# A change to a kernel

A Trainium2 kernel in raw Bass. Each change is traced through the code before it is run; then its result is given, and at the end why.

## The inputs

From the reference program:

~~~python
kernel_name = 'mk_seq_preln_d2_jaxref_r8_9b059a'
~~~

The reference program's inputs, by name, type and shape:

~~~text
L0_attn_x: bfloat16 [1, 2048, 256]
L0_attn_W_qkv: bfloat16 [256, 768]
L0_attn_b_qkv: bfloat16 [768]
L0_attn_W_out: bfloat16 [256, 256]
L0_attn_b_out: bfloat16 [256]
L0_ffn_router_w: float32 [2048, 256]
L0_ffn_router_b: float32 [2048]
L0_ffn_expert_w: float32 [8, 256, 256]
L0_ffn_expert_b: float32 [8, 256]
L1_attn_d_kv_w: float32 [64, 256]
L1_attn_d_kv_b: float32 [64]
L1_attn_u_k_w: float32 [2048, 64]
L1_attn_u_k_b: float32 [2048]
L1_attn_u_v_w: float32 [2048, 64]
L1_attn_u_v_b: float32 [2048]
L1_attn_d_q_w: float32 [64, 256]
L1_attn_d_q_b: float32 [64]
L1_attn_u_q_w: float32 [2048, 64]
L1_attn_u_q_b: float32 [2048]
L1_attn_qr_w: float32 [1024, 64]
L1_attn_qr_b: float32 [1024]
L1_attn_out_w: float32 [256, 2048]
L1_attn_out_b: float32 [256]
L1_ffn_SU_ug: float32 [256]
L1_ffn_SU_dp: float32 [1024]
L1_ffn_Wscale_ug: float32 [2048]
L1_ffn_Wscale_dp: float32 [256]
L1_ffn_W_up: float32 [1024, 256]
L1_ffn_W_gate: float32 [1024, 256]
L1_ffn_W_down: float32 [256, 1024]
~~~

## The kernel

This version passes the check below. Parts that the changes do not touch are left out, as marked.

~~~python
from contextlib import ExitStack
import concourse.bass as bass
import numpy as np
from concourse import mybir
F32 = mybir.dt.float32
BF16 = mybir.dt.bfloat16
F16 = mybir.dt.float16
F32R = mybir.dt.float32r
ACT = mybir.ActivationFunctionType
ALU = mybir.AluOpType
AX_X = mybir.AxisListType.X
P = 128
BANK = 512
# ... lines 14 to 17 left out
        self.sem, self.n = sem, 0
# ... lines 19 to 28 left out
def decoder_two_layers(nc, x_in, wq0, bq0, wk0, bk0, wv, bv, wout, bout, rwT, ewT, eb3, c_pick,
# ... lines 30 to 32 left out
    T, D = x_in.shape[1], x_in.shape[2]
    NT, KD, NB = T // P, D // P, T // BANK
    NH, HD = 16, 16
    E, O = 8, D
    EO = E * O
    C, DH = 64, 128
# ... lines 39 to 42 left out
    def sb(ctx, name, shape, dt=F32, side=None):
        return ctx.enter_context(nc.sbuf_tensor(name, shape, dt, side=side))
    def sem(name):
        return top.enter_context(nc.semaphore(name))
# ... lines 47 to 51 left out
    psS, psT, psO, psP, psTb = eight_banks(eight, 0)
# ... lines 53 to 61 left out
    def norm_vector(tiles, x, h, var_ready, root_ready, rows_ready):
# ... lines 63 to 71 left out
        dve.tensor_scalar(rstd[:, :], mv[:, :, 1], EPS, None, ALU.add).then_inc(var_ready, 1)
# ... lines 73 to 75 left out
        for t in range(NT):
            dve.tensor_scalar(h[:, t, :], x[:, t, :], mv[:, t, 0:1], rstd[:, t:t + 1],
                              ALU.subtract, ALU.mult).then_inc(rows_ready, 1)
# ... lines 79 to 85 left out
    def turn_tensor(h, idn, dt, rows_ready, turned, by_vector, by_scalar):
        per = 4 if dt == F32 else 8
        groups = turn_jobs(per)
        for g, group in enumerate(groups):
            bank = psT[g % 2][:, :] if dt == F32 else psTb[g % 2]
# ... lines 91 to 98 left out
    def turn_vector(hT, dt, turned, by_vector):
        per = 4 if dt == F32 else 8
        for g, group in enumerate(turn_jobs(per)):
            bank = psT[g % 2][:, :] if dt == F32 else psTb[g % 2]
            t, k = group[0]
            if g % 2 == 0:
                dve.wait_ge(turned, g + 1)
                dve.tensor_copy(hT[:, k, t * P:(t + per) * P], bank[:, 0:per * P]).then_inc(by_vector, 1)
    def turn_scalar(hT, dt, turned, by_scalar):
        per = 4 if dt == F32 else 8
        for g, group in enumerate(turn_jobs(per)):
            bank = psT[g % 2][:, :] if dt == F32 else psTb[g % 2]
            t, k = group[0]
            if g % 2 == 1:
                act.wait_ge(turned, g + 1)
                act.copy(hT[:, k, t * P:(t + per) * P], bank[:, 0:per * P]).then_inc(by_scalar, 1)
# ... lines 115 to 123 left out
    def first_attention():
# ... lines 125 to 134 left out
        PAIRS, W = NH // 2, HD + 1
# ... lines 136 to 156 left out
        M = ExitStack()
# ... lines 158 to 160 left out
        sums = sb(M, "sums", [P, 2, NT, W])
# ... lines 162 to 259 left out
        def tensor():
            turn_tensor(hA, identb[:, :], BF16, rows_ready, turned, by_vector, by_scalar)
            for (kind, *at), n in walked(order):
# ... lines 263 to 274 left out
                elif kind == "project":
# ... lines 276 to 280 left out
                    for t in (2 * g, 2 * g + 1):
                        cols = slice((t % 2) * D, (t % 2 + 1) * D)
# ... lines 283 to 287 left out
                elif kind == "max":
                    pair, c, r, h, j = at
                    w = BANK if j < c else (r + 1) * P
                    bank = psT[n["max"] % 2]
# ... lines 292 to 300 left out
                elif kind == "shift":
# ... lines 302 to 306 left out
                    pe.transpose(psP[:, :].bitcast(BF16)[:, 0:P], nmp[:, :], identb[:, :]).then_inc(shift_turned, 1)
                elif kind == "exp":
# ... lines 309 to 315 left out
                    for m, off, r in pieces:
                        w = BANK - r * P
                        bank = psS[:, x * BANK + off - first:x * BANK + off - first + w]
# ... lines 319 to 341 left out
                elif kind == "end":
# ... lines 343 to 357 left out
                    for g, bank in enumerate((psP, psT[1])):
                        if c:
                            pe.wait_ge(out_taken, 2 * (c - 1) + g + 1)
                        for a in range(2):
                            t = 4 * c + 2 * g + a
                            cols = slice(a * D, (a + 1) * D)
# ... lines 364 to 368 left out
        def vector():
# ... lines 370 to 378 left out
            for g in range(2):
# ... lines 380 to 388 left out
                dve.tensor_scalar(rstd[:, halves[g]], mv[:, halves[g], 1], EPS, None, ALU.add).then_inc(var_ready, 1)
            for g in range(2):
# ... lines 391 to 393 left out
                for t in range(g * HT, (g + 1) * HT):
                    dve.tensor_scalar(hA[:, t, :], x1[:, t, :], mv[:, t, 0:1], rstd[:, t:t + 1],
                                      ALU.subtract, ALU.mult).then_inc(rows_ready, 1)
# ... lines 397 to 401 left out
            for (kind, *at), n in walked(order):
# ... lines 403 to 416 left out
                elif kind == "shift":
# ... lines 418 to 421 left out
                    dve.tensor_copy(nmT[:, c % 2, :], psP[:, :].bitcast(BF16)[:, 0:P]).then_inc(shift_taken, 1)
# ... lines 423 to 425 left out
                elif kind == "norm":
# ... lines 427 to 431 left out
                    dve.reciprocal(rs[:, h, some], sums[:, h, some, HD]).then_inc(dve_step.sem, 1)
# ... lines 433 to 435 left out
                elif kind == "end":
# ... lines 437 to 440 left out
                    for g, bank in enumerate((psP, psT[1])):
                        two = slice(4 * c + 2 * g, 4 * c + 2 * g + 2)
                        dve.wait_ge(out_ready, 2 * c + g + 1)
                        dve.tensor_tensor(x1[:, two, :], bank[:, :].rearrange("p (a n) -> p a n", a=2), x1[:, two, :],
                                          ALU.add).then_inc(out_taken, 1)
# ... lines 446 to 450 left out
        def scalar():
            rows = x_in[0].rearrange("(t p) d -> p t d", p=P)
            act.dma_start(x1[:, HT:NT, :], rows[:, HT:NT, :]).then_inc(x_loaded[1], 16)
# ... lines 454 to 467 left out
            for (kind, *at), n in walked(order):
# ... lines 469 to 476 left out
                elif kind == "part":
                    part, = at
                    rows = [slice(0, 96)] if part == 0 else [slice(32 * q, 32 * q + 32) for q in range(part, 3)]
# ... lines 480 to 505 left out
                elif kind == "exp":
# ... lines 507 to 514 left out
                    act.activation(PT[:, h, first:first + width], psS[:, x * BANK:x * BANK + width], ACT.Exp).then_inc(exp_done, 1)
                elif kind == "take":
# ... lines 517 to 520 left out
                    act.copy(sums[:, h, 4 * c:4 * c + 4, :], psO[:, 0:4 * W].rearrange("p (r w) -> p r w", w=W)).then_inc(pv_taken, 1)
        def gpsimd():
            for (kind, *at), n in walked(order):
# ... lines 524 to 540 left out
                elif kind == "halve":
                    what, = at
                    if what == 0:
                        pool.wait_ge(cast_e, 1)
                        pool.tensor_tensor(ew2[1][:, :, :], ef[:, :, :], ew2[0][:, :, :].bitcast(F32), ALU.subtract).then_inc(halved, 1)
                    else:
                        pool.wait_ge(cast_r, 1)
                        pool.tensor_tensor(rw2[1][:, :, :], rf[:, :, :], rw2[0][:, :, :].bitcast(F32), ALU.subtract).then_inc(halved, 1)
                    pool.wait_ge(halved, what + 1)
                elif kind == "part":
# ... lines 551 to 553 left out
                    rows = slice(0, 96) if part == 0 else slice(64, 96)
                    pool.wait_ge(cast_b, (1, 3)[part])
                    pool.tensor_tensor(bf[rows, :], bf[rows, :], b3[rows, :], ALU.subtract).then_inc(rested_b, 1)
# ... lines 557 to 611 left out
    latent, rotary = slice(C, 2 * C), slice(0, C)
    def load_second_weights():
# ... lines 614 to 622 left out
        for rows in (rotary, latent):
            for r, src in enumerate((qr1T, qr2T)):
                sp.dma_start(qr_s[r][rows, :, :], src).then_inc(second_loaded, 16)
            for r, src in enumerate((br1, br2)):
                sp.dma_start(br_s[r][rows, :], src).then_inc(second_loaded, 16)
            sp.dma_start(trig[rows, :, :], c_trig.rearrange("r p n -> p r n")).then_inc(second_loaded, 16)
    load_second_weights()
    def mixture():
# ... lines 631 to 667 left out
        def bank(t, j):
# ... lines 669 to 673 left out
        def tensor():
# ... lines 675 to 681 left out
            def logits(t):
                for j in range(4):
                    if t >= 2:
                        pe.wait_ge((combined, scaled_ready)[j // 2], 4 * (t - 2) + 2 * (j % 2) + 2)
                    products(bank(t, j), t, rw2, 0, slice(j * BANK, (j + 1) * BANK)).then_inc(logit_ready, 1)
# ... lines 687 to 697 left out
            def experts(t):
                for j in range(4):
                    pe.wait_ge(weighed, E * t + 2 * j + 2)
                    products(bank(t, j), t, ew2, 1, slice(j * BANK, (j + 1) * BANK)).then_inc(expert_ready, 1)
# ... lines 702 to 708 left out
        def vector():
# ... lines 710 to 716 left out
            dve.tensor_scalar(rstd[:, :], mv[:, :, 1], EPS, None, ALU.add).then_inc(var_ready, 1)
# ... lines 718 to 720 left out
            for t in range(NT):
                dve.tensor_scalar(hB[:, t, :], x1[:, t, :], mv[:, t, 0:1], rstd[:, t:t + 1],
                                  ALU.subtract, ALU.mult).then_inc(rows_ready, 1)
# ... lines 724 to 741 left out
            def best_two(t):
# ... lines 743 to 748 left out
                dve.tensor_tensor(behind[:, :], second[:, :], best[:, :], ALU.subtract).then_inc(behind_ready, 1)
# ... lines 750 to 752 left out
            def add_log(t):
# ... lines 754 to 756 left out
                dve.tensor_tensor(lse[:, :], best[:, :], log[:, :], ALU.add).then_inc(lse_ready, 1)
            def low(t):
                dve.wait_ge(lse_ready, t + 1)
                dve.wait_ge(high_ready, t + 1)
                dve.tensor_tensor(lse_lo[:, :], lse[:, :], lse_hi[:, :].bitcast(F32), ALU.subtract).then_inc(low_ready, 1)
            def combine(t):
                dve.wait_ge(weighed, E * t + E // 2)
                for e in range(E // 2):
# ... lines 765 to 769 left out
                    dve.scalar_tensor_tensor(out=x2[:, t, :], in0=expert(t, e), scalar=csum[:, t % 2, e:e + 1], in1=prev,
                                             op0=ALU.mult, op1=ALU.add).then_inc(combined, 1)
# ... lines 772 to 837 left out
        def gpsimd():
            for t in range(NT):
                pool.wait_ge(scaled_ready, 4 * t + 4)
                pool.tensor_tensor(scaled[:, 0:2, :], scaled[:, 0:2, :], scaled[:, 2:4, :], ALU.add).then_inc(added, 1)
                pool.wait_ge(added, 3 * t + 1)
                pool.tensor_tensor(scaled[:, 0, :], scaled[:, 0, :], scaled[:, 1, :], ALU.add).then_inc(added, 1)
                pool.wait_ge(added, 3 * t + 2)
                pool.wait_ge(combined, 4 * t + 4)
                pool.tensor_tensor(x2[:, t, :], x2[:, t, :], scaled[:, 0, :], ALU.add).then_inc(added, 1)
# ... lines 847 to 854 left out
        psS, psT, psO, psP, psTb = eight_banks(eight, 2)
# ... lines 856 to 875 left out
    def second_attention():
# ... lines 877 to 881 left out
        lat_hi = sb(L, "lat_hi", [P, T], F32R)
        lat_lo = sb(L, "lat_lo", [P, T], F32R)
        qr_hi = [sb(L, f"qr_hi{r}", [P, NH, C], F32R) for r in range(2)]
        qr_lo = [sb(L, f"qr_lo{r}", [P, NH, C], F32R) for r in range(2)]
        k_hi, k_lo = [], []
# ... lines 887 to 896 left out
        br = [sb(L, f"br{r}", [P, NH]) for r in range(2)]
        bias_row = sb(L, "bias_row", [P, D])
        wr_hi = [sb(L, f"wr_hi{r}", [P, P], F32R) for r in range(2)]
        wr_lo = [sb(L, f"wr_lo{r}", [P, P], F32R) for r in range(2)]
        HB = 2 * BANK
        eight.close()
        banks = ExitStack()
        psS = banks.enter_context(nc.psum_tensor("psS6", [P, 3, HB], F32))
        psO = banks.enter_context(nc.psum_tensor("psOb", [P, BANK], F32))
        psP = banks.enter_context(nc.psum_tensor("psPb", [P, BANK], F32))
        def prepare():
# ... lines 908 to 919 left out
            six = [psS[:, b // 2, b % 2 * BANK:(b % 2 + 1) * BANK] for b in range(6)]
# ... lines 921 to 929 left out
            def tensor():
# ... lines 931 to 944 left out
                for h in range(NH):
                    pe.matmul(psP[:, 0:D], buv_s[:, h:h + 1].broadcast_to([P, P]), outw_s[:, h, :],
                              start=(h == 0), stop=(h == NH - 1))
                for h in range(NH):
                    ins = pe.matmul(psP[0:C, D + h:D + h + 1], uk_s[:, h, :], bq_s[:, h:h + 1], start=True, stop=True)
                ins.then_inc(small_ready, 1)
                def turn(j):
                    for k in range(KD):
                        bank = six[2 * (j % 2) + k]
# ... lines 954 to 957 left out
                        for m in range(PER):
                            t = PER * j + m
                            pe.wait_ge((rows_v, rows_a)[t % 2], t // 2 + 1)
                            ins = pe.transpose(bank[:, m * P:(m + 1) * P], hC[:, t, k * P:(k + 1) * P], ident[:, :])
# ... lines 962 to 975 left out
                for j in range(NB):
                    if j + 1 < NB:
# ... lines 978 to 981 left out
                for g in range(NB):
# ... lines 983 to 986 left out
            def vector():
                dve.memset(scale_col[rotary, :], -SCALE)
                dve.memset(scale_col[latent, :], 1.0).then_inc(scale_ready, 1)
# ... lines 990 to 997 left out
                dve.tensor_scalar(rstd[:, :], mv[:, :, 1], EPS, None, ALU.add).then_inc(var_ready, 1)
# ... lines 999 to 1003 left out
                for t in range(0, NT, 2):
                    dve.tensor_scalar(hC[:, t, :], x2[:, t, :], mv[:, t, 0:1], rstd[:, t:t + 1],
                                      ALU.subtract, ALU.mult).then_inc(rows_v, 1)
                def fold_rest(g):
                    heads = slice(1 + 8 * g, 9 + 8 * g)
                    dve.wait_ge(fold_high, g + 1)
                    dve.scalar_tensor_tensor(out=fold_lo[:, heads, :], in0=six[4 + g][0:C, :].rearrange("p (h c) -> p h c", c=C),
                                             scalar=-SCALE, in1=fold_hi[:, heads, :].bitcast(F32), op0=ALU.mult,
                                             op1=ALU.subtract).then_inc(fold_low, 1)
# ... lines 1013 to 1015 left out
                def latent_rest(j):
                    cols = slice(j * BANK, (j + 1) * BANK)
                    dve.wait_ge(lat_kv, j + 1)
                    dve.scalar_tensor_tensor(out=lat_lo[:, cols], in0=six[4 + j % 2], scalar=blat_s[:, 0:1],
                                             in1=lat_hi[:, cols].bitcast(F32), op0=ALU.add, op1=ALU.subtract).then_inc(lat_low, 1)
                    dve.tensor_reduce(top_kv[latent, j:j + 1], lat_hi[latent, cols].bitcast(F32), AX_X, ALU.max,
# ... lines 1022 to 1025 left out
                for r in range(2):
                    dve.wait_ge(qr_high, r + 1)
                    dve.scalar_tensor_tensor(out=qr_lo[r][:, :, :], in0=qr_s[r][:, :, :], scalar=scale_col[:, 0:1],
                                             in1=qr_hi[r][:, :, :].bitcast(F32), op0=ALU.mult,
                                             op1=ALU.subtract).then_inc(dve_step.sem, 1)
# ... lines 1031 to 1033 left out
                for r in range(2):
                    dve.tensor_scalar(br[r][:, :], br_s[r][:, :], scale_col[:, 0:1], None, ALU.mult).then_inc(dve_step.sem, 1)
                    dve_step.next()
                for j in range(NB):
                    if j + 1 < NB:
# ... lines 1039 to 1041 left out
                dve.tensor_reduce(top_kv[latent, NB:NB + 1], top_kv[latent, 0:NB], AX_X, ALU.max).then_inc(dve_step.sem, 1)
                dve.wait_ge(dve_step.sem, dve_step.next())
                dve.tensor_scalar(kv_unit[latent, 0:1], top_kv[latent, NB:NB + 1], 1e-30, 1.0 / KV_TOP, ALU.max,
                                  ALU.mult).then_inc(dve_step.sem, 1)
                dve.wait_ge(dve_step.sem, dve_step.next())
                dve.reciprocal(kv_unit[latent, 1:2], kv_unit[latent, 0:1]).then_inc(dve_step.sem, 1)
                dve.tensor_copy(kv_unit[rotary, 0:1], kv_unit[latent, 0:1]).then_inc(unit_ready, 1)
                dve.wait_ge(dve_step.sem, dve_step.next())
                dve.wait_ge(lat_kv, NB)
                dve.tensor_scalar(kvs[latent, :], kvs[latent, :], kv_unit[latent, 1:2], None, ALU.mult).then_inc(kv_scaled, 1)
                dve.wait_ge(small_ready, 1)
                dve.tensor_scalar(beta[latent, :], psP[0:C, D:D + NH], -SCALE, None, ALU.mult)
                dve.tensor_tensor(bias_row[:, :], psP[:, 0:D], outb_s[:, :], ALU.add)
                for g in range(NB):
                    dve.wait_ge(kv_high, g + 1)
                    kv = six[g].rearrange("p (m c) -> p m c", c=P)[:, :, C:2 * C]
                    ins = dve.tensor_tensor(kv16[:, PER * g:PER * (g + 1), REST:KW], kv, kv16[:, PER * g:PER * (g + 1), 0:C],
                                            ALU.subtract)
                dve.wait_ge(bt_scaled, 1)
                dve.scalar_tensor_tensor(out=BTr, in0=BTf, scalar=kv_unit[:, 0:1], in1=BT[0],
                                         op0=ALU.mult, op1=ALU.subtract).then_inc(bt_rest, 1)
                dve.wait_ge(bt_mid, 1)
                dve.tensor_tensor(BT[2], BTr, BT[1], ALU.subtract).then_inc(dve_step.sem, 1)
                dve.wait_ge(dve_step.sem, dve_step.next())
            def scalar():
# ... lines 1067 to 1082 left out
                for t in range(1, NT, 2):
                    act.activation(hC[:, t, :], x2[:, t, :], ACT.Identity, bias=minus_mean[:, t:t + 1],
# ... lines 1085 to 1088 left out
                def latent_high(j):
                    cols = slice(j * BANK, (j + 1) * BANK)
                    act.wait_ge(lat_ready, j + 1)
                    act.activation(lat_hi[:, cols], six[4 + j % 2], ACT.Identity, bias=blat_s[:, 0:1]).then_inc(lat_high, 1)
                    act.activation(kvs[latent, cols], six[4 + j % 2][latent, :], ACT.Identity,
                                   bias=blat_s[latent, 0:1]).then_inc(lat_kv, 1)
                take_turned(0)
                for j in range(NB):
                    if j + 1 < NB:
# ... lines 1098 to 1100 left out
                for g in range(NB):
# ... lines 1102 to 1107 left out
            def gpsimd():
# ... lines 1109 to 1111 left out
                pool.memset(kvs[rotary, :], 0.0).then_inc(cleared, 1)
                pool.wait_ge(cleared, 1)
                for j in range(NB):
                    cols = slice(j * BANK, (j + 1) * BANK)
                    pool.wait_ge(lat_high, j + 1)
                    pool.wait_ge(lat_low, j + 1)
                    for b in range(2):
                        for dst, src in ((k_hi[b], lat_hi), (k_lo[b], lat_lo)):
                            if pool_step.n:
                                pool.wait_ge(pool_step.sem, pool_step.n)
                            pool.tensor_copy(dst[latent, cols], src[latent, cols].bitcast(F32)).then_inc(pool_step.sem, 1)
# ... lines 1123 to 1134 left out
        wug = sb(late, "wug", [P, 2, KD, INTER], side="right")
# ... lines 1136 to 1141 left out
        QS, RING = 5, 4
        BATCH, LATER = 4, 9
        q_hi = sb(L, "q_hi", [P, QS, BANK], F32R)
        q_lo = sb(L, "q_lo", [P, QS, BANK], F32R)
        rot = [sb(L, f"rot{r}", [P, BANK]) for r in range(2)]
        whole = sb(L, "whole", [P, BANK])
        whole_k = sb(L, "whole_k", [P, BANK])
# ... lines 1149 to 1151 left out
        beta_h = sb(L, "beta_h", [P, 1])
        both_sums = sb(L, "both_sums", [P, 2, 2, C])
        ctxp = sb(L, "ctxp", [P, NT, 2, 2 * C], F16)
        ctxT = sb(L, "ctxT", [P, 2, 2 * BATCH, P], F16)
        part = sb(L, "part", [P, D])
        lows = sb(L, "lows", [P, 2, 2])
        shift = sb(L, "shift", [P, 2])
# ... lines 1159 to 1164 stand in the diff
        landed = [sem(f"b_landed{s}") for s in range(RING)]
        pv_done, inverted, ctx_taken, ctx_split = sem("b_pv"), sem("b_inverted"), sem("b_ctx"), sem("b_ctx_split")
        ctx_landed = [sem(f"b_ctx_landed{s}") for s in range(2)]
        out_ready, out_taken, out_added = sem("b_out"), sem("b_out_taken"), sem("b_out_added")
        small_loaded, down_loaded, up_loaded = sem("f_small"), sem("f_down"), sem("f_loaded_up")
        scaled_su, up_ready, up_high, up_low = sem("f_scales"), sem("f_up_ready"), sem("f_up_high"), sem("f_up_low")
# ... lines 1171 to 1179 left out
            return n >= TILES - INTO_TAIL
        units_at = {TILES - 2: (0, 1, 2), TILES - 1: (3, 4, 5), TILES: (6, 7)}
        unit_places = [(2, 0), (2, 1), None, (0, 0), (0, 1), (1, 0), (1, 1), (2, 0)]
        def unit_bank(i):
            if unit_places[i] is None:
# ... lines 1185 to 1190 stand in the diff
            return (2 * n + g) // RING + 1
        def q_slot(head, j):
            return (4 * head + j) % QS
        def piece_at(n):
            i = n % NT
            return i if i < 12 and n // NT + 1 < NH else None
        def rotated_by(head, p):
            return 8 * head + 2 * (p // 3) + min(p % 3, 2)
        def rested_by(head, p):
            return 4 * head + p // 3
# ... lines 1201 to 1207 left out
        def out_bank(n):
# ... lines 1209 to 1211 left out
            return (psP[:, 0:D], (psS[:, 2, BANK:BANK + D] if q < 5 else psO[:, 0:D]))[q % 2]
        turn_banks = (psS[:, 2, 0:BANK], psS[:, 2, BANK:2 * BANK])
        def steps():
            yield ("rows", 0)
            yield ("outputs", TILES - 7, TILES - 4)
            yield ("turn", 0)
            for c in range(NB):
                for m in range(2 if c else 0, NI):
# ... lines 1220 to 1223 left out
                    if (c, m) == (0, 3):
                        yield ("rows", 1)
# ... lines 1226 to 1229 left out
                if c + 1 < NB:
                    yield ("gate", c + 1, 0)
                    yield ("gate", c + 1, 1)
                yield ("down", c)
        order = list(steps())
        def tensor():
# ... lines 1236 to 1255 stand in the diff
                head, i = divmod(n, NT)
                slot, b = q_slot(head, i // 4), head % 2
# ... lines 1258 to 1265 stand in the diff
                    k = slice((2 * g + m) * BANK, (2 * g + m + 1) * BANK)
                    pe.matmul(bank, q_lo[:, slot, q], k_hi[b][:, k], start=True, stop=False)
                    pe.matmul(bank, q_hi[:, slot, q], k_lo[b][:, k], start=False, stop=False)
                    ins = pe.matmul(bank, q_hi[:, slot, q], k_hi[b][:, k], start=False, stop=True)
                ins.then_inc(score_ready, 1)
# ... lines 1271 to 1299 left out
            def output(n):
# ... lines 1301 to 1315 left out
                for s, (a, w) in enumerate(terms):
# ... lines 1317 to 1320 left out
            for piece in range(12):
                project(0, piece)
# ... lines 1323 to 1334 left out
            for kind, *at in order:
# ... lines 1336 to 1350 left out
                elif kind == "gate":
                    c, m = at
                    b, toks = m % 2, slice(c * BANK, (c + 1) * BANK)
# ... lines 1354 to 1356 left out
                    for u in range(2):
                        bank = psS[:, b, u * BANK:(u + 1) * BANK]
                        for s, (k, wp, hp) in enumerate((k, wp, hp) for k in range(KD) for wp, hp in ((1, 0), (0, 1), (0, 0))):
                            ins = pe.matmul(bank, wugH[wp][:, u, k, m * P:(m + 1) * P], hDT[hp][:, k, toks],
                                            start=(s == 0), stop=(s == 3 * KD - 1))
                    ins.then_inc(gate_ready, 1)
                elif kind == "weights":
                    pe.wait_ge(butterflied, 2 * len(halvings))
                    pe.wait_ge(tail_added, INTO_TAIL)
                    for i in range(NI):
                        if i >= 2:
                            pe.wait_ge(down_taken, i - 1)
                        pe.matmul((psO, psP)[i % 2][:, 0:D], had[:, 0, :], last[:, i, :],
                                  start=True, stop=True).then_inc(down_ready, 1)
                elif kind == "down":
# ... lines 1372 to 1374 left out
                    for q in range(Q):
# ... lines 1376 to 1378 left out
                        for m in range(NI):
                            ins = pe.matmul((psO, psP)[t % 2][:, 0:D], y[:, c % 2, m, q * P:(q + 1) * P], other[:, m, :],
                                            start=(m == 0), stop=(m == NI - 1))
                        ins.then_inc(f_out_ready, 1)
        def vector():
            for w in (*wr_hi, *wr_lo):
                ins = dve.tensor_scalar(w[:, :], ident[:, :], 0.0, None, ALU.mult)
            dve.tensor_scalar(fold_hi[:, 0, :], ident[0:C, 0:C], 0.0, None, ALU.mult)
            ins = dve.tensor_scalar(fold_lo[:, 0, :], ident[0:C, 0:C], 0.0, None, ALU.mult)
            ins.then_inc(filled, 1)
            def rotate(head, piece):
                j, kind = divmod(piece, 3)
# ... lines 1391 to 1403 stand in the diff
                if n >= TILES:
                    return
                dve.wait_ge(score_ready, 2 * n + g + 1)
                if g == 0 and n >= 2:
                    dve.wait_ge(shift_ready, n - 1)
                dve.tensor_reduce(lows[:, n % 2, g:g + 1], psS[:, (2 * n + g) % 3, :], AX_X, ALU.min).then_inc(half_min, 1)
            def whole_min(n):
# ... lines 1411 to 1415 left out
                dve.tensor_scalar(shift[:, n % 2:n % 2 + 1], lows[:, n % 2, 0:1], lows[:, n % 2, 1:2],
                                  LIFT * float(np.log(2.0)), ALU.min, ALU.add).then_inc(shift_ready, 1)
            def low(n, g):
# ... lines 1419 to 1422 left out
                dve.tensor_tensor(parts[:, s, 1, :], prob[:, g, :], parts[:, s, 0, :], ALU.subtract).then_inc(low_done, 1)
# ... lines 1424 to 1436 left out
            def low_weights(i):
                u, k, c = spread_out[i]
                cols = slice(c * BANK, (c + 1) * BANK)
                dve.wait_ge(up_high, i + 1)
                dve.scalar_tensor_tensor(out=wugH[1][:, u, k, cols], in0=unit_bank(i), scalar=su1[:, k:k + 1],
                                         in1=wugH[0][:, u, k, cols].bitcast(F32),
                                         op0=ALU.mult, op1=ALU.subtract).then_inc(up_low, 1)
            def add_output(n):
                q = n - (TILES - INTO_TAIL)
                dve.wait_ge(out_ready, outputs(n) + 1)
                dve.tensor_tensor(x2[:, n % NT, :], out_bank(n), x2[:, n % NT, :], ALU.add).then_inc(tail_added, 1)
# ... lines 1448 to 1457 left out
            def variances(g):
# ... lines 1459 to 1463 left out
                some = slice(g * NT // 2, (g + 1) * NT // 2)
                dve.tensor_scalar(rstd_f[:, some], mv_f[:, some, 1], EPS, None, ALU.add).then_inc(var_ready, 1)
            def scales(g):
                some = slice(g * NT // 2, (g + 1) * NT // 2)
                dve.wait_ge(root_ready, g + 1)
                dve.reciprocal(rstd_f[:, some], rstd_f[:, some]).then_inc(dve_step.sem, 1)
# ... lines 1470 to 1477 stand in the diff
            for n in range(TILES + 2):
                half(n + 1, 0)
                low(n, 0)
                half(n + 1, 1)
                whole_min(n + 1)
                if n < TILES and piece_at(n) is not None:
                    (rotate, rotate, rest)[piece_at(n) % 3](n // NT + 1, piece_at(n))
# ... lines 1485 to 1501 left out
            for kind, *at in order:
                if kind == "rows":
# ... lines 1504 to 1509 left out
                elif kind == "turn":
                    c, = at
                    for k in range(KD):
                        hi, lo = (part[:, k, c * BANK:(c + 1) * BANK] for part in hDT)
                        dve.wait_ge(h_high, KD * c + k + 1)
                        dve.tensor_tensor(lo, turn_banks[k][:, :], hi.bitcast(F32), ALU.subtract).then_inc(h_low, 1)
                elif kind == "gate":
# ... lines 1517 to 1521 left out
                    dve.scalar_tensor_tensor(out=y[:, c % 2, m, :], in0=psS[:, b, 0:BANK],
                                             scalar=wsc[:, 0, m:m + 1], in1=sg[:, b, :],
                                             op0=ALU.mult, op1=ALU.mult).then_inc(inner_done, 1)
                elif kind == "weights":
                    for i in range(NI):
                        dve.wait_ge(down_ready, i + 1)
                        dve.scalar_tensor_tensor(out=other[:, i, :], in0=(psO, psP)[i % 2][:, 0:D], scalar=su2[:, i:i + 1],
                                                 in1=wsd[:, :], op0=ALU.mult, op1=ALU.mult).then_inc(down_taken, 1)
                elif kind == "down":
                    c, = at
                    for q in range(Q):
# ... lines 1533 to 1536 left out
                        dve.tensor_tensor(ot[:, t % 2, :], (psO, psP)[t % 2][:, 0:D], x2[:, t, :], ALU.add).then_inc(f_out_added, 1)
        def scalar():
            def fold(head, piece, halves_scored):
                j = piece // 3
                slot = q_slot(head, j)
                act.wait_ge(piece_ready, 12 * head + piece + 1)
# ... lines 1543 to 1557 stand in the diff
                    return
                if g == 0:
                    act.wait_ge(shift_ready, n + 1)
                if n:
                    act.wait_ge(low_done, 2 * (n - 1) + g + 1)
                act.activation(prob[:, g, :], psS[:, (2 * n + g) % 3, :], ACT.Exp, bias=shift[:, n % 2:n % 2 + 1],
# ... lines 1564 to 1594 left out
            def root(g):
                some = slice(g * NT // 2, (g + 1) * NT // 2)
                act.wait_ge(var_ready, g + 1)
                act.activation(rstd_f[:, some], rstd_f[:, some], ACT.Sqrt).then_inc(root_ready, 1)
            def rows(g):
                act.wait_ge(mean_ready, g + 1)
                for t in range(g * NT // 2, (g + 1) * NT // 2):
                    act.activation(hD[:, t, :], x2[:, t, :], ACT.Identity, bias=minus_mean_f[:, t:t + 1],
                                   scale=rstd_f[:, t:t + 1]).then_inc(rows_f, 1)
            for piece in range(2, 12, 3):
                fold(0, piece, 0)
                round_queries(0, piece // 3, 0)
                round_keys(0, piece // 3)
# ... lines 1608 to 1625 left out
            for kind, *at in order:
                if kind == "rows":
# ... lines 1628 to 1630 left out
                    rows(g)
# ... lines 1632 to 1636 left out
                elif kind == "gate":
# ... lines 1638 to 1642 left out
                    act.activation(sg[:, b, :], psS[:, b, BANK:2 * BANK], ACT.Silu,
                                   scale=wsc[:, 1, m:m + 1]).then_inc(silu_done, 1)
        def gpsimd():
            def take_weights(head):
                if head:
                    pool.wait_ge(piece_ready, 12 * head)
                    pool.wait_ge(rested, 4 * head)
                done = 9 * head
                for r in range(2):
                    for w, src in ((wr_hi[r], qr_hi[r]), (wr_lo[r], qr_lo[r])):
                        for rows in (rotary, latent):
                            pool.tensor_copy(w[rows, rows], src[rows, head, :]).then_inc(weights_in, 1)
                            done += 1
                            pool.wait_ge(weights_in, done)
                pool.tensor_copy(beta_h[latent, :], beta[latent, head:head + 1]).then_inc(weights_in, 1)
                pool.wait_ge(weights_in, done + 1)
            def add_up(head, j):
# ... lines 1660 to 1669 stand in the diff
                if halves_scored:
# ... lines 1671 to 1683 stand in the diff
                head, i = divmod(n, NT)
                mean = both_sums[:, n % 2, 0, :]
                mine = slice(head % 2 * C, (head % 2 + 1) * C)
                pool.wait_ge(ctx_taken, n + 1)
                if head >= 2:
                    b = batch(n) - NT // BATCH
                    pool.wait_ge(ctx_landed[b % 2], 16 * (b // 2 + 1))
                pool.tensor_tensor(mean, mean, both_sums[:, n % 2, 1, :], ALU.add).then_inc(ctx_split, 1)
# ... lines 1692 to 1694 left out
                pool.tensor_tensor(ctxp[:, i, 1, mine], mean, ctxp[:, i, 0, mine], ALU.subtract).then_inc(ctx_split, 1)
                pool.wait_ge(ctx_split, 3 * n + 3)
            def add_bias(t):
                pool.tensor_tensor(x2[:, t, :], x2[:, t, :], bias_row[:, :], ALU.add).then_inc(pool_step.sem, 1)
                pool.wait_ge(pool_step.sem, pool_step.next())
            def add(n):
# ... lines 1701 to 1703 left out
                pool.tensor_tensor(x2[:, n % NT, :], x2[:, n % NT, :], part[:, :], ALU.add).then_inc(out_added, 1)
                pool.wait_ge(out_added, outputs(n) + 1)
            def butterfly(i):
                level, side = divmod(i, 2)
# ... lines 1708 to 1712 left out
                    pool.wait_ge(down_loaded, 16)
                pool.tensor_tensor(o[:, :, side, :], a[:, :, 0, :], a[:, :, 1, :],
                                   (ALU.add, ALU.subtract)[side]).then_inc(butterflied, 1)
            pool.wait_ge(filled, 1)
            take_weights(0)
# ... lines 1718 to 1724 stand in the diff
                j, turn = divmod(i - 2, 3)
                ahead = n < TILES and head < NH
                if n < TILES:
                    pool.wait_ge(low_done, 2 * n)
                if n < NT:
                    add_bias(n)
                add(n - LATER - 1)
# ... lines 1732 to 1739 left out
                if ahead and 2 <= i <= 13 and turn == 2:
                    rest_keys(head, j)
# ... lines 1742 to 1744 left out
        def sync():
# ... lines 1746 to 1761 left out
            def load_small():
                sp.wait_ge(rested, 4 * NH)
# ... lines 1764 to 1768 left out
            loads_at = {TILES - 2 * NT + 3 * j + kind: (kind, j) for j in range(NB) for kind in range(2)}
            def load_up(kind, j):
                u, g, c = kind, j // 2, j % 2
                sp.wait_ge(rotated, 8 * (NH - 1) + 2 * j + kind + 1)
                rows = (wupT, wgateT)[u].rearrange("(k p) n -> p k n", p=P)
                sp.dma_start(wug[:, u, g, c * BANK:(c + 1) * BANK], rows[:, g, c * BANK:(c + 1) * BANK]).then_inc(up_loaded, 16)
# ... lines 1775 to 1804 left out
def kernel(**inputs):
# ... lines 1806 to 1809 left out
    T, D = a["L0_attn_x"].shape[1:]
    NH, HD, C, DH, E = 16, 16, 64, 128, 8
# ... lines 1812 to 1815 left out
    for name, w, b1 in (("q", W[:, 0:D], b[0:D]), ("k", W[:, D:2 * D], b[D:2 * D])):
        cols = np.zeros((D, NH // 2, 2, 64), w.dtype)
        cols[..., 0:HD] = w.reshape(D, NH // 2, 2, HD)
        rows = np.zeros((NH // 2, 2, 64), w.dtype)
        rows[..., 0:HD] = b1.reshape(NH // 2, 2, HD)
        if name == "k":
            rows[..., 32:36] = 1
        lay["w" + name] = cols.reshape(D, NH // 2, P)[:, pairs]
        lay["b" + name + "0"] = rows.reshape(NH // 2, P)[pairs].T
# ... lines 1825 to 1877 left out
~~~

## The check

Each version is built for the chip and then run in the instruction-level simulator with its race detector on. The run must end, and the outputs must be finite and agree with the reference within bounds. A version can fail by a data race, a semaphore race, a deadlock, NaN or inf, wrong values, a read of memory that it has not written, or a refusal by the build. The simulator fills memory that was never written with NaN and refuses most reads of bytes that still belong to an earlier tile.

## Change 1, to the kernel above

~~~diff
--- before.py
+++ after.py
@@ -1159,6 +1159,7 @@
         filled, weights_in = sem("b_filled"), sem("b_weights")
         piece_ready, rotated, added_up = sem("b_piece"), sem("b_rotated"), sem("b_added_up")
         round_done, rests_done = sem("b_round"), sem("b_rests")
+        keys_summed, keys_rested = sem("b_keys_summed"), sem("b_keys_rested")
         folded, rested = sem("b_folded"), sem("b_rested")
         score_ready, half_min, shift_ready, exp_done = sem("b_score"), sem("b_half_min"), sem("b_shift"), sem("b_exp")
         high_done, low_done = sem("b_high"), sem("b_low")
@@ -1185,6 +1186,12 @@
                 return psP[:, :]
             r, m = unit_places[i]
             return psS[:, r, m * BANK:(m + 1) * BANK]
+        def sums(head, j):
+            return 8 * head + 2 * j - 4 if head else j
+        def piece_bank(head, piece):
+            if head:
+                return psP[:, :]
+            return psS[:, piece % 6 // 2, piece % 2 * BANK:(piece % 2 + 1) * BANK]
         def half_at(n, g):
             return (2 * n + g) % RING
         def turns(n, g):
@@ -1236,20 +1243,22 @@
             def project(head, piece):
                 j, kind = divmod(piece, 3)
                 cols = slice(j * BANK, (j + 1) * BANK)
-                if rested_by(head, piece):
-                    pe.wait_ge(rested, rested_by(head, piece))
-                if rotated_by(head, piece):
-                    pe.wait_ge(rotated, rotated_by(head, piece))
+                before = piece if head else piece - 5
+                if before > 0 or head:
+                    if rested_by(head, before):
+                        pe.wait_ge(rested, rested_by(head, before))
+                    pe.wait_ge(rotated, rotated_by(head, before))
+                bank = piece_bank(head, piece)
                 pe.wait_ge(weights_in, 9 * (head + 1))
                 if kind < 2:
-                    pe.matmul(psP[:, :], wr_lo[kind][:, :], lat_hi[:, cols], start=True, stop=False)
-                    pe.matmul(psP[:, :], wr_hi[kind][:, :], lat_lo[:, cols], start=False, stop=False)
-                    pe.matmul(psP[:, :], wr_hi[kind][:, :], lat_hi[:, cols], start=False, stop=True).then_inc(piece_ready, 1)
+                    pe.matmul(bank, wr_lo[kind][:, :], lat_hi[:, cols], start=True, stop=False)
+                    pe.matmul(bank, wr_hi[kind][:, :], lat_lo[:, cols], start=False, stop=False)
+                    pe.matmul(bank, wr_hi[kind][:, :], lat_hi[:, cols], start=False, stop=True).then_inc(piece_ready, 1)
                 else:
                     fl2, fh2 = (w[:, head:head + 2, :].rearrange("p a n -> p (a n)") for w in (fold_lo, fold_hi))
-                    pe.matmul(psP[:, :], fl2, lat_hi[0:C, cols], start=True, stop=False)
-                    pe.matmul(psP[:, :], fh2, lat_lo[0:C, cols], start=False, stop=False)
-                    pe.matmul(psP[:, :], fh2, lat_hi[0:C, cols], start=False, stop=True).then_inc(piece_ready, 1)
+                    pe.matmul(bank, fl2, lat_hi[0:C, cols], start=True, stop=False)
+                    pe.matmul(bank, fh2, lat_lo[0:C, cols], start=False, stop=False)
+                    pe.matmul(bank, fh2, lat_hi[0:C, cols], start=False, stop=True).then_inc(piece_ready, 1)
             def scores(n, g):
                 if n >= TILES:
                     return
@@ -1258,8 +1267,18 @@
                 q = slice((i % 4) * P, (i % 4 + 1) * P)
                 if 2 * n + g >= 3:
                     pe.wait_ge(exp_done, 2 * n + g - 2)
-                if i == 0 and g == 0:
-                    pe.wait_ge(rests_done, 8 * (head + 1))
+                if head == 0 and i % 4 == 0 and g == 0:
+                    pe.wait_ge(rests_done, i // 4 + 1)
+                    pe.wait_ge(rested, i // 4 + 1)
+                if n == 0:
+                    pe.wait_ge(keys_rested, 2 * (g + 1))
+                    pe.wait_ge(rotated, (6, 7)[g])
+                    pe.wait_ge(rested, 3)
+                if (n, g) == (1, 0):
+                    pe.wait_ge(rotated, 8)
+                    pe.wait_ge(rested, 4)
+                if head and i == 0 and g == 0:
+                    pe.wait_ge(rests_done, sums(head + 1, 0))
                     pe.wait_ge(rested, 4 * (head + 1))
                 for m in range(2):
                     bank = psS[:, (2 * n + g) % 3, m * BANK:(m + 1) * BANK]
@@ -1391,13 +1410,13 @@
                 cols = slice(j * BANK, (j + 1) * BANK)
                 dve.wait_ge(piece_ready, 12 * head + piece + 1)
                 if 4 * head + j:
-                    dve.wait_ge(added_up, 2 * (4 * head + j))
-                dve.scalar_tensor_tensor(out=rot[kind][:, :], in0=psP[:, :], scalar=br[kind][:, head:head + 1],
+                    dve.wait_ge(added_up, sums(head, j))
+                dve.scalar_tensor_tensor(out=rot[kind][:, :], in0=piece_bank(head, piece), scalar=br[kind][:, head:head + 1],
                                          in1=trig[:, kind, cols], op0=ALU.add, op1=ALU.mult).then_inc(rotated, 1)
             def rest(head, piece):
                 slot = q_slot(head, piece // 3)
                 dve.wait_ge(folded, 4 * head + piece // 3 + 1)
-                dve.scalar_tensor_tensor(out=q_lo[latent, slot, :], in0=psP[latent, :], scalar=beta_h[latent, 0:1],
+                dve.scalar_tensor_tensor(out=q_lo[latent, slot, :], in0=piece_bank(head, piece)[latent, :], scalar=beta_h[latent, 0:1],
                                          in1=q_hi[latent, slot, :].bitcast(F32), op0=ALU.add,
                                          op1=ALU.subtract).then_inc(rested, 1)
             def half(n, g):
@@ -1470,8 +1489,23 @@
                 dve.wait_ge(dve_step.sem, dve_step.next())
                 dve.scalar_tensor_tensor(out=minus_mean_f[:, some], in0=mv_f[:, some, 0], scalar=-1.0, in1=rstd_f[:, some],
                                          op0=ALU.mult, op1=ALU.mult).then_inc(mean_ready, 1)
-            for piece in range(12):
-                (rotate, rotate, rest)[piece % 3](0, piece)
+            def first_keys(j):
+                dve.wait_ge(rotated, 2 * j + 2)
+                dve.tensor_tensor(whole_k[rotary, :], rot[0][latent, :], rot[1][latent, :], ALU.add).then_inc(keys_summed, 1)
+            def rest_first_keys(j):
+                cols = slice(j * BANK, (j + 1) * BANK)
+                dve.wait_ge(round_done, 2 * j + 2)
+                dve.tensor_tensor(k_lo[0][rotary, cols], whole_k[rotary, :], k_hi[0][rotary, cols].bitcast(F32),
+                                  ALU.subtract).then_inc(keys_rested, 1)
+                dve.wait_ge(keys_rested, j + 1)
+            for j in range(NB):
+                rotate(0, 3 * j)
+                rotate(0, 3 * j + 1)
+                if j:
+                    rest_first_keys(j - 1)
+                first_keys(j)
+                rest(0, 3 * j + 2)
+            rest_first_keys(NB - 1)
             half(0, 0)
             half(0, 1)
             whole_min(0)
@@ -1543,15 +1577,18 @@
                 act.wait_ge(weights_in, 9 * (head + 1))
                 if halves_scored:
                     act.wait_ge(score_ready, halves_scored)
-                act.activation(q_hi[latent, slot, :], psP[latent, :], ACT.Identity,
+                act.activation(q_hi[latent, slot, :], piece_bank(head, piece)[latent, :], ACT.Identity,
                                bias=beta_h[latent, 0:1]).then_inc(folded, 1)
             def round_queries(head, j, halves_scored):
-                act.wait_ge(added_up, 2 * (4 * head + j) + 1)
+                act.wait_ge(added_up, sums(head, j) + 1)
                 if halves_scored:
                     act.wait_ge(score_ready, halves_scored)
                 act.copy(q_hi[rotary, q_slot(head, j), :], whole[rotary, :]).then_inc(round_done, 1)
             def round_keys(head, j):
-                act.wait_ge(added_up, 2 * (4 * head + j) + 2)
+                if head:
+                    act.wait_ge(added_up, sums(head, j) + 2)
+                else:
+                    act.wait_ge(keys_summed, j + 1)
                 act.copy(k_hi[head % 2][rotary, j * BANK:(j + 1) * BANK], whole_k[rotary, :]).then_inc(round_done, 1)
             def exponential(n, g):
                 if n >= TILES:
@@ -1660,10 +1697,12 @@
                 c = 4 * head + j
                 pool.wait_ge(rotated, 2 * c + 2)
                 if c:
-                    pool.wait_ge(rests_done, 2 * c)
-                for side, (out_rows, rows) in enumerate(((whole, rotary), (whole_k, latent))):
+                    pool.wait_ge(rests_done, sums(head, j))
+                if (head, j) == (1, 0):
+                    pool.wait_ge(keys_rested, NB)
+                for side, (out_rows, rows) in enumerate(((whole, rotary), (whole_k, latent))[:2 if head else 1]):
                     pool.tensor_tensor(out_rows[rotary, :], rot[0][rows, :], rot[1][rows, :], ALU.add).then_inc(added_up, 1)
-                    pool.wait_ge(added_up, 2 * c + side + 1)
+                    pool.wait_ge(added_up, sums(head, j) + side + 1)
             def rest_queries(head, j, halves_scored):
                 slot = q_slot(head, j)
                 pool.wait_ge(round_done, 2 * (4 * head + j) + 1)
@@ -1671,13 +1710,13 @@
                     pool.wait_ge(score_ready, halves_scored)
                 pool.tensor_tensor(q_lo[rotary, slot, :], whole[rotary, :], q_hi[rotary, slot, :].bitcast(F32),
                                    ALU.subtract).then_inc(rests_done, 1)
-                pool.wait_ge(rests_done, 8 * head + 2 * j + 1)
+                pool.wait_ge(rests_done, sums(head, j) + 1)
             def rest_keys(head, j):
                 cols = slice(j * BANK, (j + 1) * BANK)
                 pool.wait_ge(round_done, 2 * (4 * head + j) + 2)
                 pool.tensor_tensor(k_lo[head % 2][rotary, cols], whole_k[rotary, :], k_hi[head % 2][rotary, cols].bitcast(F32),
                                    ALU.subtract).then_inc(rests_done, 1)
-                pool.wait_ge(rests_done, 8 * head + 2 * j + 2)
+                pool.wait_ge(rests_done, sums(head, j) + 2)
             def split(n):
                 if not 0 <= n < TILES:
                     return
@@ -1718,7 +1757,6 @@
             for j in range(NB):
                 add_up(0, j)
                 rest_queries(0, j, 0)
-                rest_keys(0, j)
             take_weights(1)
             for n in range(TILES + 3):
                 head, i = n // NT + 1, n % NT
~~~

### Trace

1. Hunks in order.
   - `keys_summed` and `keys_rested` are new semaphores.
   - `sums(head, j)` renumbers `added_up` and `rests_done`. `piece_bank` puts head 0's pieces in the six banks of `psS` instead of `psP`.
   - `project` writes `bank` and computes its waits from `before`.
   - `scores` gets new waits for head 0, and `sums(head + 1, 0)` for later heads.
   - `rotate`, `rest` and `fold` read `piece_bank`. The `added_up` waits of `rotate` and `round_queries` are renumbered.
   - Vector gains `first_keys` and `rest_first_keys`, which write `whole_k` and `k_lo[0]`.
   - `round_keys` for head 0 waits on `keys_summed`.
   - Pool: `add_up` does one side for head 0, waits `keys_rested` at (1,0), and `rest_keys(0, j)` is gone.

2. Counts. A head has 12 pieces, so NB=4, NT=16 and NH=16. Head 0 now gives `added_up` one increment per j: 1..4. `sums(0,j)=j` is the count before j. Head 1, j=0 gives 8+0-4=4, which matches the four made. Head 1, j=3 gives 10, then +1 and +2 reach 12. `sums(2,0)`=12 agrees. Head 15, j=3 ends at 120+6-4+2=124, equal to 4+15·8. `rests_done` has the same shape: one per j for head 0 and two afterwards. Each of the two semaphores is raised by Pool alone, with Pool waiting after each increment. No count is off.

3. Reuse of banks by `project`. Piece 6 goes to `psS[:,0,0:512]`, last held by piece 0. `before`=1 gives `rested_by`=0 and `rotated_by(0,1)`=1, so piece 0 has been read. Piece 8: before=3, rested 1, rotated 2. Piece 2's readers are `fold` and `rest`, and `rest` waits `folded`, so rested 1 covers both. Piece 11: before=6, rested 2, rotated 4, and piece 5 is the second rest. Pieces 0..5 have no old piece in their banks. For head 1, piece 0: before=0, `rested_by`=4 and `rotated`=8, on `psP`, as in the old form.

4. Can pieces 0..5 overwrite banks that `prepare` still reads? The late readers shown are Vector's `six[g]` subtraction, after `kv_high`. `project(0,0)` waits `weights_in` 9. Pool raises that after `filled`, and `filled` sits on a Vector instruction issued after those reads. The passing code covers unsemaphored Vector work with a later increment, for example the first `memset` of `scale_col`. Scalar's use is before `kv_high`. The block boundary itself is in omitted lines. Nothing printed leaves a reader open.

5. Scores over the same banks. `scores(0,0)` writes `psS[:,0,:]`, held by pieces 6 and 7. These are rotations 5 and 6, and the wait is rotated 6. `scores(0,1)` writes `psS[:,1,:]`, held by piece 8 (rested 3) and piece 9 (rotated 7), and both are waited for. `scores(1,0)` writes `psS[:,2,:]`, held by piece 10 (rotated 8) and piece 11 (rested 4), and both are waited for. From 2n+g=3 on, the `exp_done` wait governs. Engines touch different banks while pieces overlap, so no bank collision follows.

6. Score operands. g=0 reads key columns of j=0,1, and `keys_rested` 2 implies `round_done` 4, hence `k_hi` for both. g=1 waits 4, covering j=2,3. For queries, i=0,4,8,12 wait `rests_done` and `rested` at i//4+1. That covers both halves of slot j: rotary via `round_done` 2j+1 before Pool's subtraction, latent via `folded` before `rest`. For head 1, `rests_done` 12 is everything of head 1.

7. `whole_k`. `first_keys(j)` writes it after `rest_first_keys(j-1)`. That call waited `round_done` 2j, so Scalar's reading copy has ended, and it closes with `dve.wait_ge(keys_rested, j + 1)` for Vector's own read. Pool's first write, in `add_up(1,0)`, waits `keys_rested` 4. The read in `rest_first_keys` of what `first_keys` wrote is ordered through `keys_summed`, Scalar and `round_done`.

8. `rot`. Pool's read is covered by `added_up` ≥ j. Does anything order `first_keys(j-1)`, which reads the latent rows on Vector, before `rotate(0, 3j)` overwrites them? At j=1 the queue is `first_keys(0)`, `rest(0,2)`, `rotate(0,3)`. The waits between are `folded` 1, `piece_ready` 4 and `added_up` 1, and none carries `keys_summed` 1. So only Vector's own queue orders this write after the read. The Trainium skill, on the Vector engine, says an instruction does not start until the eight-stage pipe has emptied, and that this does not make a read after a write safe. The hazard here is the other kind: the earlier instruction consumes its inputs before the later one starts. The values are therefore right. Whether the detector accepts it rests on treating one strict FIFO engine as ordered for a write after a read. `half` waits on `shift_ready` for such a case, but there `half_min` already implied the order, so that wait is no proof of need. This stays a residual risk.

9. Operand legality. `first_keys` has both inputs at partition 64 and its output at 0. `rest_first_keys` has both inputs at partition 0. Two SBUF inputs start in the same quadrant in each, so the Trainium skill's held-pair hang does not arise. Vector may write the F32R tensor, as it does for `q_lo`. Each instruction has at most one PSUM input.

10. Deadlock walk. `rest_first_keys(0)` waits `round_done` 2. Scalar does fold 0, then queries after `added_up` 1, then keys after `keys_summed` 1, all issued earlier. `rest(0,5)` waits `folded` 2, and Scalar reaches it after keys 0. PE piece 8 needs rested 1, which needs only piece 2. Pool `add_up(0,1)` needs rotated 4 and `rests_done` 1. `rotate(0,6)` needs `added_up` 2, from `add_up(0,1)`. At the end, `rest_first_keys(3)` needs `round_done` 8, whose inputs precede it. `take_weights(1)` needs `piece_ready` 12 and rested 4. No cycle appears.

11. Pool's loss of `rest_keys(0, j)` also removes its wait on `round_done` 2j+2. Who protects Scalar's read of `whole`? `rest_queries` waits `round_done` 2j+1, so that is closed. `whole_k` is closed in step 7. Other users of the renumbered semaphores may stand in omitted lines, and nothing printed uses an old count.

12. Weighing. Counts, banks and operands all close. The riskiest new access is `rotate(0, 3j)` over `rot` after `first_keys(j-1)`, closed by Vector's in-order queue for a write after a read rather than by a semaphore. A detector stricter than the engine would make that a data race. The forecast is a pass, with that reservation.

Verdict before the run: it passes the check (chance of passing: 69 in 100).

### Result

The version failed with a data race.

~~~text
RaceCondition: Single-core race (core 0)
WRITE(rot0) without proper synchronization with prior op READ(rot0) which is DVE instruction #1328, but this WRITE is only synchronized with DVE instructions through #1327.
Prior Instruction I-12714 : DVE TensorTensor wait:S[b_rotated]>=2 out=[dt.float32@whole_k_set:[[512, 64], [1, 512]]] in=[dt.float32@rot0_set+32768:[[512, 64], [1, 512]], dt.float32@rot1_set+32768:[[512, 64], [1, 512]]] op=AluOpType.add  update:S[b_keys_summed]++1
Current Instruction I-12719 : DVE TensorScalarPtr wait:S[b_added_up]>=1 out=[dt.float32@rot0_set:[[512, 128], [1, 512]]] in=[dt.float32@psS6_set+1536:[[3072, 128], [1, 512]], dt.float32@br0_set:[[16, 128], [1, 1]], dt.float32@trig_set+512:[[4096, 128], [1, 512]]] op0=AluOpType.add reverse0=False op1=AluOpType.mult reverse1=False apply_transpose=False is_tensor_scalar_addr=False is_scalar_tensor_tensor=True is_tensor_tensor_scan=False negate_second_output=False  update:S[b_rotated]++1
~~~

## Trying a fix

Step 8 found it as its residual risk: I-12714 is `first_keys(0)` reading `rot0`, instruction #1328, and I-12719 is `rotate(0, 3)`, synchronized only through #1327. The repair is to make Vector wait for `keys_summed` before either `rot` tile is rewritten; ending `first_keys` with it covers both.

~~~diff
--- before.py
+++ after.py
@@ -1493,4 +1493,5 @@
                 dve.wait_ge(rotated, 2 * j + 2)
                 dve.tensor_tensor(whole_k[rotary, :], rot[0][latent, :], rot[1][latent, :], ALU.add).then_inc(keys_summed, 1)
+                dve.wait_ge(keys_summed, j + 1)
             def rest_first_keys(j):
                 cols = slice(j * BANK, (j + 1) * BANK)
~~~

Each `first_keys(j)` raises `keys_summed` to j + 1, and the new wait asks for exactly that, so the reads of both `rot` tiles end before the next rotation. The increment is already issued on the same queue and depends on nothing later, so no deadlock arises. Counts and space stay as they were. The remaining risk is a second race hidden behind this one, most likely at the reuse of the `psS` banks, whose left-out neighbours cannot be checked. Chance of passing: 83 in 100.

The patched version passed the check.

The run confirms that ending `first_keys` with the wait satisfies the race detector; the patched version was not run on a chip. The patch cures the fault. The wait also stands before `rest(0, 3 * j + 2)`, which does not touch `rot`; by the model of held instructions named below, that instruction already starts only after `first_keys(j)` has finished. At j=3 the wait is spare, because `rest_first_keys(3)` waits `round_done` 8. A wait before `rotate(0, 3 * j)` would also do.

## Why change 1 failed

The deciding rule comes from the message: the race detector does not count program order on DVE as ordering a write after an earlier DVE read. A semaphore that the read raises, waited on before the write, supplies that order.

In the kernel before the change, Pool did both additions, and `added_up` >= 2 covered both reads of `rot`.

By the Trainium skill's model of held Vector instructions, only the checker objects to this pair: `rest(0, 2)` writes from partition 64 after `first_keys(0)` wrote from partition 0, so it is held.

The trace in hindsight. The forecast of a pass was wrong. Step 8 closed the pair with "So only Vector's own queue orders this write after the read" and called it a residual risk. It left open whether the checker accepts a same-engine write after a read, and the verdict then assumed that it does.

The change itself argued otherwise. `rest_first_keys` ends with `dve.wait_ge(keys_rested, j + 1)`, a Vector wait on a Vector increment, protecting `whole_k` from the next `first_keys` in just such a case. Step 7 relied on that wait, while `rot` had no counterpart until the patched version.

Step 8 also set aside the `shift_ready` wait in `half` by naming `half_min`. An indirect order also runs through `shift_ready`, `exp_done` and `score_ready`.

Its chip argument skipped the skill's caveat that an instruction which is not held starts earlier. The firmer ground is the held `rest(0, 2)`. Step 12 repeats the closure by queue order. The counts in steps 2, 3 and 5 recount correctly.

To carry over. When one of a buffer's reads moves from Pool to Vector, check that a wait or an explicit drain orders the next Vector write after the moved read, for example a wait directly on a semaphore that the read raises or through a chain that starts from it, as `round_done` 8 does at j=3. In raw Bass this race detector does not accept Vector's queue order for a write after a read.
